# A change to a kernel

A Trainium2 kernel in Tile for eight cores. Each change is traced through the code before it is run; then its result is given, and at the end why.

## The inputs

From the reference program:

~~~python
kernel_name = 'mk_seq_preln_d1_jaxref_r4_8b9ab8'
~~~

The reference program's inputs, by name, type and shape, before any split over the cores:

~~~text
L0_attn_x: bfloat16 [2, 1024, 512]
L0_attn_Wq: bfloat16 [512, 64]
L0_attn_Wk: bfloat16 [512, 64]
L0_attn_Wv: bfloat16 [512, 128]
L0_attn_Wo: bfloat16 [128, 512]
L0_attn_Wb: bfloat16 [512, 64]
L0_attn_bb: bfloat16 [64]
L0_attn_Wd: bfloat16 [512, 64]
L0_attn_bd: bfloat16 [64]
L0_ffn_w1: bfloat16 [1408, 512]
L0_ffn_w2: bfloat16 [1408, 512]
L0_ffn_w3: bfloat16 [512, 1408]
~~~

## The kernel

This version passes the check below.

~~~python
import numpy as np
import ml_dtypes
from concourse import mybir
import concourse.bass as bass
from concourse.libnrt import PhysicalAddress, get_dma_mask_from_physical, logical_to_physical_core_id
A = mybir.AluOpType
F = mybir.ActivationFunctionType
ET = mybir.EngineType
BF = mybir.dt.bfloat16
F32 = mybir.dt.float32
F16 = mybir.dt.float16
I16 = mybir.dt.int16
U16 = mybir.dt.uint16
ALL8 = ("core_a", "core_b", "hbm")
EPS_LN = 1e-5
EPS_Q = 1e-8
NW = 1408 * 512
LEV = [64, 32, 16, 8, 4]
NLEV = len(LEV)
NCOL = 9
def input_shard_spec():
    return {
        "L0_attn_x": ("core_a", ("core_b", "hbm"), None),
        "L0_ffn_w1": (ALL8, None),
        "L0_ffn_w2": (ALL8, None),
        "L0_ffn_w3": (ALL8, None),
    }
def _tables():
    C = 128
    r = np.arange(C)[:, None]
    t = np.arange(C)[None, :]
    M = np.zeros((C, NCOL + 1, C), np.float32)
    M[:, 0] = -1.0 * (r <= t)
    for i, b in enumerate(LEV):
        mid = t // (2 * b) * 2 * b + b
        M[:, 1 + i] = -1.0 * np.where(t < mid, (r > t) & (r < mid), (r >= mid) & (r <= t))
    for j in range(3):
        M[:, 6 + j] = -1.0 * ((r <= t) & (r > 4 * (t // 4) + j))
    M[:, 9] = -1.0 * (r > t)
    mask = np.zeros((C, 3, C), np.float32)
    s = np.arange(C)[:, None]
    mask[:, 0] = (s // 4 == t // 4) & (s <= t)
    for i, b in ((1, 4), (2, 8)):
        mask[:, i] = (s // (2 * b) == t // (2 * b)) & (s % (2 * b) < b) & (t % (2 * b) >= b)
    return M.reshape(C, -1), mask.reshape(C, -1)
def kernel(tc, ins, outs):
    nc = tc.nc
    out = outs[0]
    G8 = [list(range(8))]
    x = ins["L0_attn_x"]
    M_np, mask_np = _tables()
    mt_d = nc.inline_tensor(M_np.astype(np.float16), name="mt")
    mk_d = nc.inline_tensor(mask_np.astype(np.float16), name="mk")
    id_d = nc.inline_tensor(np.eye(128, dtype=np.float32).astype(ml_dtypes.bfloat16), name="ident")
    cm_np = np.zeros((8, 128, 5), np.float32)
    for c in range(8):
        m = [1.0 if j < c % 4 else 0.0 for j in range(3)]
        cm_np[c, :] = [1 - m[1], 1 - m[2], m[0], m[1], m[2]]
    cm_d = nc.inline_tensor(cm_np, name="coremask")
    v, s, pe, gp, sy = nc.vector, nc.scalar, nc.tensor, nc.gpsimd, nc.sync
    with tc.sbuf_pool(name="sb", bufs=1) as sb, tc.psum_pool(name="ps", bufs=1) as ps:
        def T(shape, dt, name):
            return sb.tile(shape, dt, name=name)
        def P(tag, shape=None, dt=F32, name=None):
            return ps.tile(shape or [128, 512], dt, name=name or tag, tag=tag)
        MP = [(0, 4), (4, 8), (8, 11)]
        KP = [(0, 6), (6, 11)]
        gall = T([128, 8, 4], F32, "gall")
        sall = T([128, 8, 130], BF, "sall")
        w12all = [T([128, 8, (b - a) * 128], BF, f"w12all{i}") for i, (a, b) in enumerate(MP)]
        w3all = [T([128, 8, (b - a) * 64], BF, f"w3all{i}") for i, (a, b) in enumerate(KP)]
        land = [T([128, 8, 512], BF, "land0"), T([128, 8, 256], BF, "land1"), T([128, 8, 256], BF, "land2")]
        shared = [gall, sall] + w12all + w3all + land
        with tc.collective(replica_groups=G8, shared_outs=[t[:] for t in shared], sems=13) as cc, \
                tc.manual_schedule(engines={ET.PE, ET.Activation, ET.DVE, ET.SP}):
            sem = iter(cc.sems)
            def bcast(dst, src):
                h = next(sem)
                inc = cc.remote_dma_broadcast_einops(dst[:], src, remote_sem=h, repeat="R p f -> S p R f")
                cc.wait_inc(h, inc, acquire=[dst[:]])
            s.preload_act_table_set("natural_log_exp_and_others")
            x_sb = T([128, 2, 512], BF, "x_sb")
            W3 = T([128, 3, 4, 64], BF, "W3")
            Wv = T([128, 4, 128], BF, "Wv")
            Wq = T([128, 4, 64], BF, "Wq")
            stage = T([128, 4, 64], BF, "stage_wb")
            v4 = lambda nm: ins[nm][:, :].rearrange("(p a) k -> p a k", a=4)
            w12 = [T([88, 2, 512], BF, f"w{i}s") for i in (1, 2)]
            w3s = T([64, 1408], BF, "w3s")
            Mt = T([128, 1280], F16, "Mt")
            mk = T([128, 384], F16, "mk")
            wo = T([128, 512], BF, "wo")
            cm = T([128, 5], F32, "cm")
            ident = T([128, 128], BF, "ident_sb")
            brow = T([1, 128], BF, "brow")
            bst = T([1, 64], BF, "bst")
            sy.dma_start(out=x_sb[:, 0, :], in_=x[0, 0:128, :])
            sy.dma_start(out=stage[:], in_=v4("L0_attn_Wb"))
            sy.dma_start(out=x_sb[:, 1, :], in_=x[0, 128:256, :])
            sy.dma_start(out=W3[:, 1], in_=v4("L0_attn_Wd"))
            sy.dma_start(out=W3[:, 2], in_=v4("L0_attn_Wk"))
            for i, nm in enumerate(("L0_ffn_w1", "L0_ffn_w2")):
                sy.dma_start(out=w12[i][:], in_=ins[nm][:, :].rearrange("(j p) d -> p j d", j=2))
            sy.dma_start(out=Wv[:], in_=v4("L0_attn_Wv"))
            sy.dma_start(out=w3s[:], in_=ins["L0_ffn_w3"][:, :])
            sy.dma_start(out=Mt[:], in_=mt_d[:, :])
            sy.dma_start(out=Wq[:], in_=v4("L0_attn_Wq"))
            sy.dma_start(out=wo[:], in_=ins["L0_attn_Wo"][:, :])
            pid_sp = sy.partition_id()
            sy.dma_start(out=cm[:], in_=cm_d[bass.ds(pid_sp, 1), :, :].rearrange("o p f -> (o p) f"))
            gp.dma_start(out=ident[:], in_=id_d[:, :])
            gp.dma_start(out=bst[:], in_=ins["L0_attn_bb"][:].rearrange("(o k) -> o k", o=1))
            gp.dma_start(out=brow[:, 64:128], in_=ins["L0_attn_bd"][:].rearrange("(o k) -> o k", o=1))
            ones = T([128, 128], BF, "ones")
            gp.memset(ones[:], 1.0)
            onesf = T([128, 128], F32, "onesf")
            gp.memset(onesf[:], 1.0)
            neg = T([128, 128], F16, "neg")
            gp.memset(neg[:], -1.0)
            gp.tensor_scalar(out=brow[:, 0:64], in0=bst[:], scalar1=-1.0, scalar2=None, op0=A.mult)
            gp.dma_start(out=mk[:], in_=mk_d[:, :])
            kz = T([128, 516], BF, "kz")
            gp.memset(kz[:], 0.0)
            tl = T([128, 2], F32, "tl")
            gp.memset(tl[:], 1.0)
            dmy = T([128, 128], BF, "dmy")
            v.memset(dmy[:], 0.0)
            epst = T([128, 1], F32, "epst")
            v.memset(epst[:], EPS_LN)
            gpart = T([128, 4], F32, "gpart")
            v.memset(gpart[:], 0.0)
            s_send = T([128, 130], BF, "s_send")
            v.memset(s_send[:, 128:130], 0.0)
            pid_v = v.partition_id()
            base_v = (pid_v // 4) * 4
            s.activation(W3[:, 0], stage[:], F.Copy, scale=-1.0)
            def fill(dst, n):
                for _ in range(n):
                    pe.matmul(dst[:, 0:128], lhsT=dmy[:], rhs=dmy[:], start=True, stop=True)
            fill(P("b4", name="DM"), 37)
            def stats(src, tag):
                st = T([128, 6], F32, "st" + tag)
                v.bn_stats(st[:], src)
                mv = T([128, 2], F32, "mv" + tag)
                return lambda: (v.bn_aggr(mv[:], st[:]), mv)[1]
            def rstd(mv, tag):
                lv = T([128, 1], F32, "lv" + tag)
                s.activation(lv[:], mv[:, 1:2], F.Ln, bias=epst[:])
                rs = T([128, 1], F32, "rs" + tag)
                s.activation(rs[:], lv[:], F.Exp, scale=-0.5)
                return rs
            xT = T([128, 4, 256], BF, "xT")
            hx = T([128, 2, 512], BF, "hx")
            tpx = [P("b3", [128, 4, 128], BF, "tpx0"), P("b7", [128, 4, 128], BF, "tpx1")]
            TM = [P(f"b{c}", name=f"TM{c}") for c in range(2)]
            KM = P("b4", name="KM")
            V = P("b2", name="V")
            def xpose(c):
                for a in range(4):
                    pe.transpose(tpx[c][:, a, :], hx[:, c, :].rearrange("p (d a) -> p a d", a=4)[:, a, :], ident[:])
            def proj(c):
                cs = slice(c * 128, (c + 1) * 128)
                for a in range(4):
                    pe.matmul(TM[c][:, 0:192], lhsT=xT[:, a, cs], rhs=W3[:, :, a, :], start=(a == 0), stop=False)
                pe.matmul(TM[c][:, 0:128], lhsT=ones[0:1, :], rhs=brow[:, :], start=False, stop=True)
            def projv(c):
                cs = slice(c * 128, (c + 1) * 128)
                for a in range(4):
                    pe.matmul(V[:, c * 128:(c + 1) * 128], lhsT=xT[:, a, cs], rhs=Wv[:, a, :], start=(a == 0), stop=(a == 3))
            def projk(c, g, w, bias):
                cs = slice(c * 128, (c + 1) * 128)
                o = KM[c * 64:(c + 1) * 64, g * 128:(g + 1) * 128]
                for a in range(4):
                    pe.matmul(o, lhsT=w[:, a, :], rhs=xT[:, a, cs], start=(a == 0), stop=(a == 3 and not bias))
                if bias:
                    pe.matmul(o, lhsT=brow[:, 64:128], rhs=ones[0:1, :], start=False, stop=True)
            def apply(dst, src, mv, rs):
                v.tensor_scalar(out=dst, in0=src, scalar1=mv[:, 0:1], scalar2=rs[:], op0=A.subtract, op1=A.mult)
            ab = T([88, 2, 1024], BF, "ab")
            ab3 = T([64, 1408], BF, "ab3")
            def absw(dst, src):
                v.tensor_scalar(out=dst.bitcast(U16), in0=src.bitcast(U16), scalar1=0x7FFF, scalar2=None, op0=A.bitwise_and)
            raw12 = T([128, 1408], BF, "raw12")
            raw3 = T([128, 11, 64], BF, "raw3")
            tpw = {}
            def wpose(i):
                if i < 2:
                    tp = tpw[i] = P(f"b{6 - i}", [128, 4, 176], BF, f"tpw{i}")
                    for k in range(4):
                        for j in range(2):
                            pe.transpose(tp[:, k, j * 88:(j + 1) * 88], w12[i][:, j, k * 128:(k + 1) * 128], ident[0:88, 0:88])
                else:
                    tp = tpw[2] = P("b4", [128, 11, 64], BF, "tpw3")
                    for m in range(11):
                        pe.transpose(tp[:, m, :], w3s[:, m:1408:11], ident[0:64, 0:64])
            def wevac(i, p, f):
                a, b = MP[p]
                o = raw12[:, a * 128:b * 128].rearrange("p (q m w k) -> p w k q m", q=16, w=2, k=4)[:, i]
                f(o, tpw[i][:].rearrange("p k (q m) -> p k q m", m=11)[:, :, :, a:b])
            e = T([128, 2, 128], F32, "e")
            u = T([128, 2, 128], F32, "u")
            l = T([128, 2, 128], F32, "l")
            L = T([128, 2, 64], F16, "L")
            Lf = L[:].rearrange("p c k -> p (c k)")
            dtm = T([128, 2, 64], F32, "dtm")
            dk = T([128, 2, 64], F32, "dk")
            vsb = T([128, 2, 128], BF, "vsb")
            ek = T([128, 128], F32, "ek")
            uk = T([128, 128], F32, "uk")
            lk = T([128, 128], F32, "lk")
            def sp_u(dst, src):
                v.tensor_scalar(out=dst, in0=src, scalar1=1e18, scalar2=1.0, op0=A.min, op1=A.add)
            def sp_L(c):
                v.scalar_tensor_tensor(out=L[:, c], in0=TM[c][:, 0:64], scalar=6.0e4, in1=l[:, c, 0:64], op0=A.min, op1=A.max)
            def sp_d(c):
                v.tensor_tensor(out=dtm[:, c], in0=TM[c][:, 64:128], in1=l[:, c, 64:128], op=A.max)
            f0 = stats(x_sb[:, 0], "a0")
            mv0 = f0()
            f1 = stats(x_sb[:, 1], "a1")
            rs0 = rstd(mv0, "a0")
            mv1 = f1()
            rs1 = rstd(mv1, "a1")
            apply(hx[:, 0], x_sb[:, 0], mv0, rs0)
            xpose(0)
            wpose(0)
            apply(hx[:, 1], x_sb[:, 1], mv1, rs1)
            xpose(1)
            absw(ab[:, 0], w12[0][:].rearrange("p j d -> p (j d)"))
            s.copy(xT[:, :, 0:128], tpx[0][:])
            absw(ab[:, 1], w12[1][:].rearrange("p j d -> p (j d)"))
            v.tensor_copy(xT[:, :, 128:256], tpx[1][:])
            fill(TM[0], 2)
            proj(0)
            proj(1)
            for p in range(3):
                wevac(0, p, s.copy)
            absw(ab3[:], w3s[:])
            s.activation(e[:, 0], TM[0][:, 0:128], F.Exp)
            projv(0)
            projv(1)
            sp_u(u[:, 0], e[:, 0])
            s.activation(l[:, 0], u[:, 0], F.Ln)
            GP = P("b3", name="GP")
            for i in range(2):
                for k in range(8):
                    pe.matmul(GP[:, i:i + 1], lhsT=ab[:, i, k * 128:(k + 1) * 128], rhs=ones[0:88, 0:1], start=(k == 0), stop=(k == 7))
            for k in range(11):
                pe.matmul(GP[:, 2:3], lhsT=ab3[:, k * 128:(k + 1) * 128], rhs=ones[0:64, 0:1], start=(k == 0), stop=(k == 10))
            s.activation(e[:, 1], TM[1][:, 0:128], F.Exp)
            sp_L(0)
            for c in range(2):
                projk(c, 2, W3[:, 1], True)
            sp_u(u[:, 1], e[:, 1])
            s.copy(vsb[:], V[:, 0:256].rearrange("p (c d) -> p c d", c=2))
            s.activation(l[:, 1], u[:, 1], F.Ln)
            sp_d(0)
            v.tensor_copy(gpart[:, 0:3], GP[:, 0:3])
            bcast(gall, gpart[:])
            sp_L(1)
            v.tensor_tensor(out=dk[:, 0], in0=TM[0][:, 128:192], in1=dtm[:, 0], op=A.mult)
            sfx = Mt[:, 1152:1280]
            SU = P("b7", name="SU")
            pe.matmul(SU[:, 0:64], lhsT=sfx, rhs=L[:, 0, :], start=True, stop=False)
            pe.matmul(SU[:, 0:64], lhsT=neg[:], rhs=L[:, 1, :], start=False, stop=True)
            pe.matmul(SU[:, 64:128], lhsT=sfx, rhs=L[:, 1, :], start=True, stop=True)
            pe.matmul(SU[:, 128:192], lhsT=sfx, rhs=L[:, 0, :], start=True, stop=True)
            for h in range(2):
                hs = slice(h * 64, h * 64 + 64)
                pe.matmul(SU[hs, 192:193], lhsT=L[:, 0, :], rhs=neg[:, 0:1], start=True, stop=False)
                pe.matmul(SU[hs, 192:193], lhsT=L[:, 1, :], rhs=neg[:, 0:1], start=False, stop=True)
            pe.matmul(SU[64:128, 193:194], lhsT=L[:, 0, :], rhs=neg[:, 0:1], start=True, stop=True)
            sp_d(1)
            for g, w in ((1, W3[:, 2]), (0, Wq)):
                for c in range(2):
                    projk(c, g, w, False)
            v.tensor_tensor(out=dk[:, 1], in0=TM[1][:, 128:192], in1=dtm[:, 1], op=A.mult)
            es = T([128, 192], F32, "es")
            s.activation(es[:], SU[:, 0:192], F.Exp)
            s.activation(s_send[:, 128:129], SU[:, 192:193], F.Exp)
            s.activation(tl[64:128, 0:1], SU[64:128, 193:194], F.Exp)
            DA = P("b5", name="DA")
            pe.matmul(DA[:], lhsT=Lf, rhs=Mt[:, 512:1024], start=True, stop=True)
            s.activation(ek[:], KM[:, 256:384], F.Exp)
            ks = T([128, 192], BF, "ks")
            v.tensor_tensor(out=ks[:, 0:128], in0=es[:, 0:128], in1=dk[:].rearrange("p c k -> p (c k)"), op=A.mult)
            v.tensor_tensor(out=ks[:, 128:192], in0=es[:, 128:192], in1=dk[:, 0], op=A.mult)
            sp_u(uk[:], ek[:])
            ST = P("b3", name="ST")
            for h in range(2):
                hs = slice(h * 64, h * 64 + 64)
                for c in range(2):
                    pe.matmul(ST[hs, 0:128], lhsT=ks[:, c * 64:(c + 1) * 64], rhs=vsb[:, c, :], start=(c == 0), stop=(c == 1))
            pe.matmul(ST[64:128, 128:256], lhsT=ks[:, 128:192], rhs=vsb[:, 0, :], start=True, stop=True)
            E = T([128, NCOL, 128], BF, "E")
            Ef = E[:].rearrange("p n t -> p (n t)")
            s.activation(Ef[:, 512:1024], DA[:], F.Exp)
            s.activation(lk[:], uk[:], F.Ln)
            v.tensor_copy(s_send[:, 0:128], ST[:, 0:128])
            bcast(sall, s_send[:])
            D2 = P("b2", name="D2")
            pe.matmul(D2[:, 0:128], lhsT=Lf, rhs=Mt[:, 1024:1152], start=True, stop=True)
            wpose(1)
            DB = P("b7", name="DB")
            pe.matmul(DB[:], lhsT=Lf, rhs=Mt[:, 0:512], start=True, stop=True)
            qb = T([128, 128], BF, "qb")
            v.tensor_copy(qb[:], KM[:, 0:128])
            dkm = T([128, 128], F32, "dkm")
            v.tensor_tensor(out=dkm[:], in0=KM[:, 256:384], in1=lk[:], op=A.max)
            s.activation(Ef[:, 1024:1152], D2[:, 0:128], F.Exp)
            dkb = T([128, 128], BF, "dkb")
            s.activation(Ef[:, 0:512], DB[:], F.Exp)
            for p in range(3):
                wevac(1, p, s.copy)
            S0 = T([128, 128], BF, "S0")
            s.copy(S0[64:128], ST[64:128, 128:256])
            v.tensor_tensor(out=dkb[:], in0=KM[:, 128:256], in1=dkm[:], op=A.mult)
            GA = P("b3", name="GA")[:, 0:32]
            pe.matmul(GA, lhsT=onesf[:], rhs=gall[:].rearrange("p r f -> p (r f)"), start=True, stop=True)
            SC, OT, Y = {}, {}, {}
            for c in range(2):
                SC[c] = P(f"b{c}", name=f"SC{c}")
            Q = T([128, NCOL, 128], BF, "Q")
            K = T([128, NLEV, 128], BF, "K")
            def qmul(a, b):
                v.tensor_tensor(out=Q[:, a:b], in0=E[:, a:b], in1=qb[:].unsqueeze(1).to_broadcast([128, b - a, 128]), op=A.mult)
            def kmul(a, b):
                v.tensor_tensor(out=K[:, a:b], in0=E[:, 1 + a:1 + b], in1=dkb[:].unsqueeze(1).to_broadcast([128, b - a, 128]), op=A.mult)
            qmul(4, 9)
            v.tensor_copy(kz[:].rearrange("p (j s) -> p j s", s=129)[:, :, 0:128:4], dkb[:].rearrange("p (t j) -> p j t", j=4))
            kmul(3, 5)
            v.memset(SC[0][:, 384:512], 0.0)
            gam = T([128, 4], F32, "gam")
            v.tensor_reduce(out=gam[:], in_=GA.rearrange("p (r f) -> p f r", r=8), axis=mybir.AxisListType.X, op=A.add)
            inv = T([128, 4], F32, "inv")
            qmul(0, 4)
            v.tensor_scalar(out=inv[:], in0=gam[:], scalar1=1.0 / NW, scalar2=EPS_Q, op0=A.mult, op1=A.add)
            kmul(0, 3)
            v.reciprocal(inv[:], inv[:])
            q12 = T([128, 176, 2, 4], I16, "q12")
            q3 = T([128, 704], I16, "q3")
            s12 = T([128, 1408], BF, "s12")
            s3 = T([128, 704], BF, "s3")
            r12 = raw12[:].rearrange("p (i w k) -> p i w k", w=2, k=4)
            q12f = q12[:].rearrange("p i w k -> p (i w k)")
            def quant(p0, p1):
                a, b = MP[p0][0] * 16, MP[p1 - 1][1] * 16
                for w in range(2):
                    v.tensor_scalar(out=q12[:, a:b, w, :], in0=r12[:, a:b, w, :], scalar1=inv[:, w:w + 1], scalar2=1.0, op0=A.mult, op1=A.min)
                v.tensor_scalar(out=s12[:, 8 * a:8 * b], in0=q12f[:, 8 * a:8 * b], scalar1=-1.0, scalar2=None, op0=A.max)
                for i in range(p0, p1):
                    bcast(w12all[i], s12[:, MP[i][0] * 128:MP[i][1] * 128])
            quant(0, 1)
            wpose(2)
            am = T([128, 2, 512], BF, "am")
            def score_a(c):
                rows = slice(c * 64, (c + 1) * 64)
                S = SC[c]
                for j in range(4):
                    rhs = qb[rows, :] if j == 3 else Q[rows, 6 + j, :]
                    pe.matmul(S[:, 0:128], lhsT=kz[rows, j * 128:(j + 1) * 128], rhs=rhs, start=(j == 0), stop=(j == 3))
                for i, li in ((1, 4), (2, 3)):
                    pe.matmul(S[:, i * 128:(i + 1) * 128], lhsT=K[rows, li, :], rhs=Q[rows, 1 + li, :], start=True, stop=True)
            def score_b(c):
                rows = slice(c * 64, (c + 1) * 64)
                S = SC[c]
                for li in range(3):
                    b = LEV[li]
                    for p0 in range(0, 128, 2 * b):
                        pe.matmul(S[p0:p0 + b, 384 + p0 + b:384 + p0 + 2 * b], lhsT=K[rows, li, p0:p0 + b], rhs=Q[rows, 1 + li, p0 + b:p0 + 2 * b], start=True, stop=True)
            def attend(c, lo, hi):
                o = OT[c][:, 0:128]
                for i in range(lo, hi):
                    pe.matmul(o, lhsT=vsb[:, c, :], rhs=am[:, c, i * 128:(i + 1) * 128], start=(i == 0), stop=False)
            Qw = T([128, 2, 128], BF, "Qw")
            Qc = T([128, 3, 128], BF, "Qc")
            def incoming(c):
                rows = slice(c * 64, (c + 1) * 64)
                o = OT[c][:, 0:128]
                for j in (2, 1, 0):
                    rhs = Qc[rows, 2] if j == 2 else Qw[rows, j]
                    pe.matmul(o, lhsT=Sl[rows, j, :], rhs=rhs, start=False, stop=(j == 0))
            oT = T([128, 256], BF, "oT")
            def wo_mm(c):
                pe.matmul(Y[c][:], lhsT=oT[:, c * 128:(c + 1) * 128], rhs=wo[:], start=False, stop=True)
            cp = T([128, 3], F32, "cp")
            v.tensor_scalar(out=cp[:], in0=cm[:, 2:5], scalar1=tl[:, 0:1], scalar2=None, op0=A.mult)
            fill(SC[0], 8)
            score_a(0)
            score_b(0)
            for j in range(3):
                s.activation(Qc[:, j], Q[:, 0], F.Copy, scale=cp[:, j:j + 1])
            v.memset(SC[1][:, 384:512], 0.0)
            v.tensor_tensor(out=am[:, 0, 0:384], in0=SC[0][:, 0:384], in1=mk[:], op=A.mult)
            s.copy(am[:, 0, 384:512], SC[0][:, 384:512])
            s.copy(raw3[:], tpw[2][:])
            OT[0] = P("b2", name="OT0")
            score_a(1)
            score_b(1)
            Y[0] = P("b5", name="Y0")
            pe.matmul(Y[0][:], lhsT=ident[:], rhs=x_sb[:, 0, :], start=True, stop=False)
            attend(0, 0, 4)
            tt = T([128, 2], F32, "tt")
            v.tensor_tensor(out=tt[:], in0=sall[:, bass.ds(base_v + 1, 2), 128], in1=cm[:, 0:2], op=A.max)
            Sl = T([128, 3, 128], BF, "Sl")
            v.tensor_copy(Sl[:], sall[:, bass.ds(base_v, 3), 0:128])
            v.tensor_scalar(out=Qw[:, 1], in0=Qc[:, 1], scalar1=tt[:, 1:2], scalar2=None, op0=A.mult)
            v.tensor_scalar(out=Qw[:, 0], in0=Qc[:, 0], scalar1=tt[:, 0:1], scalar2=tt[:, 1:2], op0=A.mult, op1=A.mult)
            incoming(0)
            s.copy(oT[:, 0:128], OT[0][:, 0:128])
            wo_mm(0)
            v.tensor_tensor(out=am[:, 1, 0:384], in0=SC[1][:, 0:384], in1=mk[:], op=A.mult)
            s.copy(am[:, 1, 384:512], SC[1][:, 384:512])
            OT[1] = P("b4", name="OT1")
            Y[1] = P("b6", name="Y1")
            pe.matmul(Y[1][:], lhsT=ident[:], rhs=x_sb[:, 1, :], start=True, stop=False)
            attend(1, 0, 4)
            pe.matmul(OT[1][:, 0:128], lhsT=S0[64:128], rhs=Q[64:128, 0, :], start=False, stop=False)
            incoming(1)
            ysb = T([128, 2, 512], F32, "ysb")
            f0 = stats(Y[0][:], "b0")
            mv0 = f0()
            s.copy(ysb[:, 0], Y[0][:])
            rs0 = rstd(mv0, "b0")
            v.tensor_copy(oT[:, 128:256], OT[1][:, 0:128])
            wo_mm(1)
            hy = T([128, 2, 512], BF, "hy")
            x2T = T([128, 2, 4, 128], BF, "x2T")
            tpy = [P("b3", [128, 4, 128], BF, "tpy0"), P("b7", [128, 4, 128], BF, "tpy1")]
            def ypose(c):
                for a in range(4):
                    pe.transpose(tpy[c][:, a, :], hy[:, c, a * 128:(a + 1) * 128], ident[:])
            quant(1, 3)
            for h in range(2):
                hs = slice(h * 256, h * 256 + 256)
                apply(hy[:, 0, hs], ysb[:, 0, hs], mv0, rs0)
            ypose(0)
            f1 = stats(Y[1][:], "b1")
            v.tensor_copy(x2T[:, 0], tpy[0][:])
            mv1 = f1()
            s.copy(ysb[:, 1], Y[1][:])
            rs1 = rstd(mv1, "b1")
            s.preload_act_table_set("sigmoid_and_others")
            apply(hy[:, 1], ysb[:, 1], mv1, rs1)
            v.tensor_scalar(out=q3[:], in0=raw3[:].rearrange("p m h -> p (m h)"), scalar1=inv[:, 2:3], scalar2=1.0, op0=A.mult, op1=A.min)
            v.tensor_scalar(out=s3[:], in0=q3[:], scalar1=-1.0, scalar2=None, op0=A.max)
            for i in range(len(KP)):
                bcast(w3all[i], s3[:, KP[i][0] * 64:KP[i][1] * 64])
            hid = T([128, 2, 11, 128], BF, "hid")
            GR = [(0, 2), (2, 4), (4, 6), (6, 8), (8, 10), (10, 11)]
            XB = [0, 2, 5, 1]
            xn = [0]
            def up(c, g):
                m0, m1 = GR[g]
                n = m1 - m0
                X = P(f"b{XB[xn[0] % 4]}", [128, 2, 2, 128], F32, f"X{c}_{g}")
                xn[0] += 1
                for w in range(2):
                    for m in range(m0, m1):
                        pi = [i for i, (a, b) in enumerate(MP) if a <= m < b][0]
                        st8 = (MP[pi][1] - MP[pi][0]) * 8
                        wv = w12all[pi][:].rearrange("p r f -> p (r f)").rearrange("p (c s) -> p s c", s=st8)
                        for k in range(4):
                            pe.matmul(X[:, w, m - m0, :], lhsT=wv[:, (m - MP[pi][0]) * 8 + w * 4 + k, :], rhs=x2T[:, c, k, :], start=(k == 0), stop=(k == 3))
                sg = sb.tile([128, 2, 128], F32, name="sg", tag="sg", bufs=3)
                s.activation(sg[:, 0:n], X[:, 0, 0:n], F.Sigmoid)
                v.tensor_tensor(out=hid[:, c, m0:m1, :], in0=X[:, 1, 0:n], in1=sg[:, 0:n], op=A.mult)
            def down(c, d0, d1):
                for m in range(11):
                    pi = [i for i, (a, b) in enumerate(KP) if a <= m < b][0]
                    wv = w3all[pi][:].rearrange("p r (m d) -> p m r d", d=64)
                    pe.matmul(Z[c][:, d0 * 64:d1 * 64], lhsT=hid[:, c, m, :], rhs=wv[:, m - KP[pi][0], d0:d1], start=(m == 0), stop=(m == 10))
            def settle(c, d0, d1):
                v.tensor_tensor(out=zsb[:, c, d0:d1], in0=Z[c][:, d0:d1], in1=ysb[:, c, d0:d1], op=A.add)
            zsb = T([128, 2, 512], BF, "zsb")
            Z = {}
            for g in range(2):
                up(0, g)
            ypose(1)
            s.copy(x2T[:, 1], tpy[1][:])
            for g in range(2, 6):
                up(0, g)
            for g in range(2):
                up(1, g)
            Z[0] = P("b3", name="Z0")
            down(0, 0, 8)
            settle(0, 0, 512)
            for g in range(2, 6):
                up(1, g)
            Z[1] = P("b7", name="Z1")
            for h in range(2):
                down(1, 4 * h, 4 * h + 4)
                settle(1, h * 256, h * 256 + 256)
            psem = list(sem)[:6]
            ov = out[:, :, :].rearrange("b t d -> (b t) d").rearrange("(r c p) d -> c p r d", c=2, p=128)
            pieces = [(0, 0, 512), (1, 0, 256), (1, 256, 512)]
            for arm in tc.SwitchCoreId([ET.Pool, ET.SP], n=128):
                r = arm.logical % 8
                phys = [logical_to_physical_core_id(arm.logical - r + q, arm.node_id_4, trn_type="TRN2") for q in range(8)]
                masks = [get_dma_mask_from_physical(p, phys[0]) for p in phys]
                pa = PhysicalAddress.from_phys(phys[0], node_id=arm.node_id_4)
                for i, (c, d0, d1) in enumerate(pieces):
                    if r:
                        cc.remote_dma(land[i][:, r, :], zsb[:, c, d0:d1], remote_sem=psem[2 * i + (r >= 4)], pid=pa.pnc, routing_id=pa.rid, dma_engine_mask=masks[r])
                    else:
                        sy.dma_start(out=ov[c][:, 0, d0:d1], in_=zsb[:, c, d0:d1])
                        for h, (a, b) in enumerate(((1, 4), (4, 8))):
                            cc.wait_inc(psem[2 * i + h], sum(bin(masks[q]).count("1") for q in range(a, b)), acquire=[land[i][:, a:b]])
                            sy.dma_start(out=ov[c][:, a:b, d0:d1], in_=land[i][:, a:b])
~~~

## The check

Each version is built for the chip and then run in the instruction-level simulator with its race detector on. The run must end, and the outputs must be finite and agree with the reference within bounds. A version can fail by a data race, a semaphore race, a deadlock, NaN or inf, wrong values, a read of memory that it has not written, or a refusal by the build. The simulator fills memory that was never written with NaN and refuses most reads of bytes that still belong to an earlier tile. Tile gives a tile its slot at its first write; tiles of one tag take their slots in the order in which the code first writes them, while other ready work may be reordered; a deadlock over slots is found when the kernel is built. The race detector takes semaphore waits and drains, with what follows from them, as order. Queue order serves between TensorE's matmuls and transposes, except in the row-tile case below; on another engine it does not order a compute instruction's write after an earlier compute instruction's read, whatever the distance. It also counts as data races, when nothing orders them, two engines on one PSUM bank and 32-partition quadrant, reads included; two matmuls from different row tiles of one tiling mode into one bank and quadrant; and two Pool instructions in which different Q7 cores both read or both write the same 16 partitions, the cores being counted from each operand's start partition. A wait on an engine's compute instruction covers its earlier compute instructions. Most reads of SBUF or PSUM bytes last written under another tensor's name are refused, padding included.

## Change 1, to the kernel above

~~~diff
--- before.py
+++ after.py
@@ -92,8 +92,10 @@
             wo = T([128, 512], BF, "wo")
             cm = T([128, 5], F32, "cm")
             ident = T([128, 128], BF, "ident_sb")
-            brow = T([1, 128], BF, "brow")
+            brow = T([128, 128], BF, "brow")
             bst = T([1, 64], BF, "bst")
+            bdc = T([128, 1], BF, "bdc")
+            top = T([128, 128], BF, "top")
             sy.dma_start(out=x_sb[:, 0, :], in_=x[0, 0:128, :])
             sy.dma_start(out=stage[:], in_=v4("L0_attn_Wb"))
             sy.dma_start(out=x_sb[:, 1, :], in_=x[0, 128:256, :])
@@ -110,15 +112,22 @@
             sy.dma_start(out=cm[:], in_=cm_d[bass.ds(pid_sp, 1), :, :].rearrange("o p f -> (o p) f"))
             gp.dma_start(out=ident[:], in_=id_d[:, :])
             gp.dma_start(out=bst[:], in_=ins["L0_attn_bb"][:].rearrange("(o k) -> o k", o=1))
-            gp.dma_start(out=brow[:, 64:128], in_=ins["L0_attn_bd"][:].rearrange("(o k) -> o k", o=1))
+            gp.memset(brow[:], 0.0)
+            gp.dma_start(out=brow[0:1, 64:128], in_=ins["L0_attn_bd"][:].rearrange("(o k) -> o k", o=1))
+            gp.memset(top[:], 0.0)
+            gp.memset(top[0:1, :], 1.0)
             ones = T([128, 128], BF, "ones")
             gp.memset(ones[:], 1.0)
             onesf = T([128, 128], F32, "onesf")
             gp.memset(onesf[:], 1.0)
             neg = T([128, 128], F16, "neg")
             gp.memset(neg[:], -1.0)
-            gp.tensor_scalar(out=brow[:, 0:64], in0=bst[:], scalar1=-1.0, scalar2=None, op0=A.mult)
+            gp.tensor_scalar(out=brow[0:1, 0:64], in0=bst[:], scalar1=-1.0, scalar2=None, op0=A.mult)
             gp.dma_start(out=mk[:], in_=mk_d[:, :])
+            for c in range(2):
+                gp.dma_start(out=bdc[c * 64:(c + 1) * 64, :], in_=ins["L0_attn_bd"][:].rearrange("(k o) -> k o", o=1))
+            bdf = T([128, 1], F32, "bdf")
+            gp.tensor_copy(bdf[:], bdc[:])
             kz = T([128, 516], BF, "kz")
             gp.memset(kz[:], 0.0)
             tl = T([128, 2], F32, "tl")
@@ -162,18 +171,16 @@
                 cs = slice(c * 128, (c + 1) * 128)
                 for a in range(4):
                     pe.matmul(TM[c][:, 0:192], lhsT=xT[:, a, cs], rhs=W3[:, :, a, :], start=(a == 0), stop=False)
-                pe.matmul(TM[c][:, 0:128], lhsT=ones[0:1, :], rhs=brow[:, :], start=False, stop=True)
+                pe.matmul(TM[c][:, 0:128], lhsT=top[:], rhs=brow[:], start=False, stop=True)
             def projv(c):
                 cs = slice(c * 128, (c + 1) * 128)
                 for a in range(4):
                     pe.matmul(V[:, c * 128:(c + 1) * 128], lhsT=xT[:, a, cs], rhs=Wv[:, a, :], start=(a == 0), stop=(a == 3))
-            def projk(c, g, w, bias):
+            def projk(c, g, w):
                 cs = slice(c * 128, (c + 1) * 128)
                 o = KM[c * 64:(c + 1) * 64, g * 128:(g + 1) * 128]
                 for a in range(4):
-                    pe.matmul(o, lhsT=w[:, a, :], rhs=xT[:, a, cs], start=(a == 0), stop=(a == 3 and not bias))
-                if bias:
-                    pe.matmul(o, lhsT=brow[:, 64:128], rhs=ones[0:1, :], start=False, stop=True)
+                    pe.matmul(o, lhsT=w[:, a, :], rhs=xT[:, a, cs], start=(a == 0), stop=(a == 3))
             def apply(dst, src, mv, rs):
                 v.tensor_scalar(out=dst, in0=src, scalar1=mv[:, 0:1], scalar2=rs[:], op0=A.subtract, op1=A.mult)
             ab = T([88, 2, 1024], BF, "ab")
@@ -185,7 +192,7 @@
             tpw = {}
             def wpose(i):
                 if i < 2:
-                    tp = tpw[i] = P(f"b{6 - i}", [128, 4, 176], BF, f"tpw{i}")
+                    tp = tpw[i] = P(f"b{5 + i}", [128, 4, 176], BF, f"tpw{i}")
                     for k in range(4):
                         for j in range(2):
                             pe.transpose(tp[:, k, j * 88:(j + 1) * 88], w12[i][:, j, k * 128:(k + 1) * 128], ident[0:88, 0:88])
@@ -228,97 +235,106 @@
             absw(ab[:, 0], w12[0][:].rearrange("p j d -> p (j d)"))
             s.copy(xT[:, :, 0:128], tpx[0][:])
             absw(ab[:, 1], w12[1][:].rearrange("p j d -> p (j d)"))
+            wpose(1)
             v.tensor_copy(xT[:, :, 128:256], tpx[1][:])
-            fill(TM[0], 2)
             proj(0)
             proj(1)
             for p in range(3):
                 wevac(0, p, s.copy)
             absw(ab3[:], w3s[:])
             s.activation(e[:, 0], TM[0][:, 0:128], F.Exp)
+            wevac(1, 0, s.copy)
             projv(0)
             projv(1)
             sp_u(u[:, 0], e[:, 0])
             s.activation(l[:, 0], u[:, 0], F.Ln)
+            for c in range(2):
+                projk(c, 2, W3[:, 1])
+            s.activation(e[:, 1], TM[1][:, 0:128], F.Exp)
+            sp_L(0)
             GP = P("b3", name="GP")
             for i in range(2):
                 for k in range(8):
                     pe.matmul(GP[:, i:i + 1], lhsT=ab[:, i, k * 128:(k + 1) * 128], rhs=ones[0:88, 0:1], start=(k == 0), stop=(k == 7))
             for k in range(11):
                 pe.matmul(GP[:, 2:3], lhsT=ab3[:, k * 128:(k + 1) * 128], rhs=ones[0:64, 0:1], start=(k == 0), stop=(k == 10))
-            s.activation(e[:, 1], TM[1][:, 0:128], F.Exp)
-            sp_L(0)
-            for c in range(2):
-                projk(c, 2, W3[:, 1], True)
             sp_u(u[:, 1], e[:, 1])
+            s.activation(l[:, 1], u[:, 1], F.Ln)
             s.copy(vsb[:], V[:, 0:256].rearrange("p (c d) -> p c d", c=2))
-            s.activation(l[:, 1], u[:, 1], F.Ln)
             sp_d(0)
+            sp_L(1)
+            s.activation(ek[:], KM[:, 256:384], F.Exp, bias=bdf[:])
+            v.tensor_tensor(out=dk[:, 0], in0=TM[0][:, 128:192], in1=dtm[:, 0], op=A.mult)
+            sp_u(uk[:], ek[:])
             v.tensor_copy(gpart[:, 0:3], GP[:, 0:3])
             bcast(gall, gpart[:])
-            sp_L(1)
-            v.tensor_tensor(out=dk[:, 0], in0=TM[0][:, 128:192], in1=dtm[:, 0], op=A.mult)
+            sp_d(1)
+            s.activation(lk[:], uk[:], F.Ln)
             sfx = Mt[:, 1152:1280]
             SU = P("b7", name="SU")
+            pe.matmul(SU[:, 64:128], lhsT=sfx, rhs=L[:, 1, :], start=True, stop=True)
+            pe.matmul(SU[:, 128:192], lhsT=sfx, rhs=L[:, 0, :], start=True, stop=True)
             pe.matmul(SU[:, 0:64], lhsT=sfx, rhs=L[:, 0, :], start=True, stop=False)
             pe.matmul(SU[:, 0:64], lhsT=neg[:], rhs=L[:, 1, :], start=False, stop=True)
-            pe.matmul(SU[:, 64:128], lhsT=sfx, rhs=L[:, 1, :], start=True, stop=True)
-            pe.matmul(SU[:, 128:192], lhsT=sfx, rhs=L[:, 0, :], start=True, stop=True)
             for h in range(2):
                 hs = slice(h * 64, h * 64 + 64)
                 pe.matmul(SU[hs, 192:193], lhsT=L[:, 0, :], rhs=neg[:, 0:1], start=True, stop=False)
                 pe.matmul(SU[hs, 192:193], lhsT=L[:, 1, :], rhs=neg[:, 0:1], start=False, stop=True)
             pe.matmul(SU[64:128, 193:194], lhsT=L[:, 0, :], rhs=neg[:, 0:1], start=True, stop=True)
-            sp_d(1)
-            for g, w in ((1, W3[:, 2]), (0, Wq)):
-                for c in range(2):
-                    projk(c, g, w, False)
             v.tensor_tensor(out=dk[:, 1], in0=TM[1][:, 128:192], in1=dtm[:, 1], op=A.mult)
+            DA = P("b5", name="DA")
+            pe.matmul(DA[:], lhsT=Lf, rhs=Mt[:, 512:1024], start=True, stop=True)
             es = T([128, 192], F32, "es")
             s.activation(es[:], SU[:, 0:192], F.Exp)
             s.activation(s_send[:, 128:129], SU[:, 192:193], F.Exp)
             s.activation(tl[64:128, 0:1], SU[64:128, 193:194], F.Exp)
-            DA = P("b5", name="DA")
-            pe.matmul(DA[:], lhsT=Lf, rhs=Mt[:, 512:1024], start=True, stop=True)
-            s.activation(ek[:], KM[:, 256:384], F.Exp)
+            for c in range(2):
+                projk(c, 1, W3[:, 2])
             ks = T([128, 192], BF, "ks")
             v.tensor_tensor(out=ks[:, 0:128], in0=es[:, 0:128], in1=dk[:].rearrange("p c k -> p (c k)"), op=A.mult)
             v.tensor_tensor(out=ks[:, 128:192], in0=es[:, 128:192], in1=dk[:, 0], op=A.mult)
-            sp_u(uk[:], ek[:])
+            dkm = T([128, 128], F32, "dkm")
+            dkb = T([128, 128], BF, "dkb")
+            v.scalar_tensor_tensor(out=dkm[:], in0=KM[:, 256:384], scalar=bdf[:], in1=lk[:], op0=A.add, op1=A.max)
+            E = T([128, NCOL, 128], BF, "E")
+            Ef = E[:].rearrange("p n t -> p (n t)")
+            s.activation(Ef[:, 512:1024], DA[:], F.Exp)
             ST = P("b3", name="ST")
             for h in range(2):
                 hs = slice(h * 64, h * 64 + 64)
                 for c in range(2):
                     pe.matmul(ST[hs, 0:128], lhsT=ks[:, c * 64:(c + 1) * 64], rhs=vsb[:, c, :], start=(c == 0), stop=(c == 1))
             pe.matmul(ST[64:128, 128:256], lhsT=ks[:, 128:192], rhs=vsb[:, 0, :], start=True, stop=True)
-            E = T([128, NCOL, 128], BF, "E")
-            Ef = E[:].rearrange("p n t -> p (n t)")
-            s.activation(Ef[:, 512:1024], DA[:], F.Exp)
-            s.activation(lk[:], uk[:], F.Ln)
+            for c in range(2):
+                projk(c, 0, Wq)
+            D2 = P("b2", name="D2")
+            pe.matmul(D2[:, 0:128], lhsT=Lf, rhs=Mt[:, 1024:1152], start=True, stop=True)
+            GA = P("b7", name="GA")[:, 0:32]
+            pe.matmul(GA, lhsT=onesf[:], rhs=gall[:].rearrange("p r f -> p (r f)"), start=True, stop=True)
+            DB = P("b0", name="DB")
+            pe.matmul(DB[:], lhsT=Lf, rhs=Mt[:, 0:512], start=True, stop=True)
+            v.tensor_tensor(out=dkb[:], in0=KM[:, 128:256], in1=dkm[:], op=A.mult)
             v.tensor_copy(s_send[:, 0:128], ST[:, 0:128])
             bcast(sall, s_send[:])
-            D2 = P("b2", name="D2")
-            pe.matmul(D2[:, 0:128], lhsT=Lf, rhs=Mt[:, 1024:1152], start=True, stop=True)
-            wpose(1)
-            DB = P("b7", name="DB")
-            pe.matmul(DB[:], lhsT=Lf, rhs=Mt[:, 0:512], start=True, stop=True)
+            wevac(1, 1, s.copy)
+            wevac(1, 2, s.copy)
+            v.tensor_copy(kz[:].rearrange("p (j s) -> p j s", s=129)[:, :, 0:128:4], dkb[:].rearrange("p (t j) -> p j t", j=4))
             qb = T([128, 128], BF, "qb")
-            v.tensor_copy(qb[:], KM[:, 0:128])
-            dkm = T([128, 128], F32, "dkm")
-            v.tensor_tensor(out=dkm[:], in0=KM[:, 256:384], in1=lk[:], op=A.max)
+            s.copy(qb[:], KM[:, 0:128])
             s.activation(Ef[:, 1024:1152], D2[:, 0:128], F.Exp)
-            dkb = T([128, 128], BF, "dkb")
             s.activation(Ef[:, 0:512], DB[:], F.Exp)
-            for p in range(3):
-                wevac(1, p, s.copy)
             S0 = T([128, 128], BF, "S0")
             s.copy(S0[64:128], ST[64:128, 128:256])
-            v.tensor_tensor(out=dkb[:], in0=KM[:, 128:256], in1=dkm[:], op=A.mult)
-            GA = P("b3", name="GA")[:, 0:32]
-            pe.matmul(GA, lhsT=onesf[:], rhs=gall[:].rearrange("p r f -> p (r f)"), start=True, stop=True)
+            gam = T([128, 4], F32, "gam")
+            inv = T([128, 4], F32, "inv")
+            v.tensor_reduce(out=gam[:], in_=GA.rearrange("p (r f) -> p f r", r=8), axis=mybir.AxisListType.X, op=A.add)
+            cp = T([128, 3], F32, "cp")
+            v.tensor_scalar(out=cp[:], in0=cm[:, 2:5], scalar1=tl[:, 0:1], scalar2=None, op0=A.mult)
+            v.tensor_scalar(out=inv[:], in0=gam[:], scalar1=1.0 / NW, scalar2=EPS_Q, op0=A.mult, op1=A.add)
+            v.reciprocal(inv[:], inv[:])
             SC, OT, Y = {}, {}, {}
             for c in range(2):
-                SC[c] = P(f"b{c}", name=f"SC{c}")
+                SC[c] = P("b1" if c else "b5", name=f"SC{c}")
             Q = T([128, NCOL, 128], BF, "Q")
             K = T([128, NLEV, 128], BF, "K")
             def qmul(a, b):
@@ -326,16 +342,7 @@
             def kmul(a, b):
                 v.tensor_tensor(out=K[:, a:b], in0=E[:, 1 + a:1 + b], in1=dkb[:].unsqueeze(1).to_broadcast([128, b - a, 128]), op=A.mult)
             qmul(4, 9)
-            v.tensor_copy(kz[:].rearrange("p (j s) -> p j s", s=129)[:, :, 0:128:4], dkb[:].rearrange("p (t j) -> p j t", j=4))
             kmul(3, 5)
-            v.memset(SC[0][:, 384:512], 0.0)
-            gam = T([128, 4], F32, "gam")
-            v.tensor_reduce(out=gam[:], in_=GA.rearrange("p (r f) -> p f r", r=8), axis=mybir.AxisListType.X, op=A.add)
-            inv = T([128, 4], F32, "inv")
-            qmul(0, 4)
-            v.tensor_scalar(out=inv[:], in0=gam[:], scalar1=1.0 / NW, scalar2=EPS_Q, op0=A.mult, op1=A.add)
-            kmul(0, 3)
-            v.reciprocal(inv[:], inv[:])
             q12 = T([128, 176, 2, 4], I16, "q12")
             q3 = T([128, 704], I16, "q3")
             s12 = T([128, 1408], BF, "s12")
@@ -349,8 +356,9 @@
                 v.tensor_scalar(out=s12[:, 8 * a:8 * b], in0=q12f[:, 8 * a:8 * b], scalar1=-1.0, scalar2=None, op0=A.max)
                 for i in range(p0, p1):
                     bcast(w12all[i], s12[:, MP[i][0] * 128:MP[i][1] * 128])
+            qmul(0, 4)
+            kmul(0, 3)
             quant(0, 1)
-            wpose(2)
             am = T([128, 2, 512], BF, "am")
             def score_a(c):
                 rows = slice(c * 64, (c + 1) * 64)
@@ -382,34 +390,34 @@
             oT = T([128, 256], BF, "oT")
             def wo_mm(c):
                 pe.matmul(Y[c][:], lhsT=oT[:, c * 128:(c + 1) * 128], rhs=wo[:], start=False, stop=True)
-            cp = T([128, 3], F32, "cp")
-            v.tensor_scalar(out=cp[:], in0=cm[:, 2:5], scalar1=tl[:, 0:1], scalar2=None, op0=A.mult)
-            fill(SC[0], 8)
+            for c in range(2):
+                fill(SC[c][:, 384:512], 1)
             score_a(0)
             score_b(0)
             for j in range(3):
                 s.activation(Qc[:, j], Q[:, 0], F.Copy, scale=cp[:, j:j + 1])
-            v.memset(SC[1][:, 384:512], 0.0)
+            wpose(2)
             v.tensor_tensor(out=am[:, 0, 0:384], in0=SC[0][:, 0:384], in1=mk[:], op=A.mult)
             s.copy(am[:, 0, 384:512], SC[0][:, 384:512])
-            s.copy(raw3[:], tpw[2][:])
             OT[0] = P("b2", name="OT0")
+            attend(0, 0, 4)
             score_a(1)
             score_b(1)
-            Y[0] = P("b5", name="Y0")
-            pe.matmul(Y[0][:], lhsT=ident[:], rhs=x_sb[:, 0, :], start=True, stop=False)
-            attend(0, 0, 4)
             tt = T([128, 2], F32, "tt")
             v.tensor_tensor(out=tt[:], in0=sall[:, bass.ds(base_v + 1, 2), 128], in1=cm[:, 0:2], op=A.max)
             Sl = T([128, 3, 128], BF, "Sl")
             v.tensor_copy(Sl[:], sall[:, bass.ds(base_v, 3), 0:128])
             v.tensor_scalar(out=Qw[:, 1], in0=Qc[:, 1], scalar1=tt[:, 1:2], scalar2=None, op0=A.mult)
             v.tensor_scalar(out=Qw[:, 0], in0=Qc[:, 0], scalar1=tt[:, 0:1], scalar2=tt[:, 1:2], op0=A.mult, op1=A.mult)
+            Y[0] = P("b0", name="Y0")
+            pe.matmul(Y[0][:], lhsT=ident[:], rhs=x_sb[:, 0, :], start=True, stop=False)
             incoming(0)
             s.copy(oT[:, 0:128], OT[0][:, 0:128])
             wo_mm(0)
             v.tensor_tensor(out=am[:, 1, 0:384], in0=SC[1][:, 0:384], in1=mk[:], op=A.mult)
             s.copy(am[:, 1, 384:512], SC[1][:, 384:512])
+            s.copy(raw3[:], tpw[2][:])
+            quant(1, 3)
             OT[1] = P("b4", name="OT1")
             Y[1] = P("b6", name="Y1")
             pe.matmul(Y[1][:], lhsT=ident[:], rhs=x_sb[:, 1, :], start=True, stop=False)
@@ -419,26 +427,26 @@
             ysb = T([128, 2, 512], F32, "ysb")
             f0 = stats(Y[0][:], "b0")
             mv0 = f0()
+            s.copy(oT[:, 128:256], OT[1][:, 0:128])
             s.copy(ysb[:, 0], Y[0][:])
             rs0 = rstd(mv0, "b0")
-            v.tensor_copy(oT[:, 128:256], OT[1][:, 0:128])
             wo_mm(1)
+            f1 = stats(Y[1][:], "b1")
             hy = T([128, 2, 512], BF, "hy")
             x2T = T([128, 2, 4, 128], BF, "x2T")
             tpy = [P("b3", [128, 4, 128], BF, "tpy0"), P("b7", [128, 4, 128], BF, "tpy1")]
             def ypose(c):
                 for a in range(4):
                     pe.transpose(tpy[c][:, a, :], hy[:, c, a * 128:(a + 1) * 128], ident[:])
-            quant(1, 3)
+            fill(P("b5", name="DM2"), 24)
             for h in range(2):
                 hs = slice(h * 256, h * 256 + 256)
                 apply(hy[:, 0, hs], ysb[:, 0, hs], mv0, rs0)
             ypose(0)
-            f1 = stats(Y[1][:], "b1")
-            v.tensor_copy(x2T[:, 0], tpy[0][:])
             mv1 = f1()
             s.copy(ysb[:, 1], Y[1][:])
             rs1 = rstd(mv1, "b1")
+            v.tensor_copy(x2T[:, 0], tpy[0][:])
             s.preload_act_table_set("sigmoid_and_others")
             apply(hy[:, 1], ysb[:, 1], mv1, rs1)
             v.tensor_scalar(out=q3[:], in0=raw3[:].rearrange("p m h -> p (m h)"), scalar1=inv[:, 2:3], scalar2=1.0, op0=A.mult, op1=A.min)
@@ -447,7 +455,7 @@
                 bcast(w3all[i], s3[:, KP[i][0] * 64:KP[i][1] * 64])
             hid = T([128, 2, 11, 128], BF, "hid")
             GR = [(0, 2), (2, 4), (4, 6), (6, 8), (8, 10), (10, 11)]
-            XB = [0, 2, 5, 1]
+            XB = [5, 2, 1, 0]
             xn = [0]
             def up(c, g):
                 m0, m1 = GR[g]
~~~

### Trace

1. The hunks in order.
 - `brow` grows to [128,128]; new SBUF tiles `bdc`, `top` and `bdf`.
 - On Pool: `brow` and `top` are zeroed, row 0 is filled, two DMAs fill `bdc`, and a copy makes `bdf`.
 - The bias matmul of `proj` becomes K=128; `projk` loses its bias matmul.
 - `tpw0` moves to b5 and `tpw1` to b6; `wpose(1)` and `wevac(1,0)` go earlier; `fill(TM[0], 2)` goes.
 - The `projk`, GP, softplus, SU, DA and ST parts are reordered. `ek` takes `bias=bdf`; `dkm` is a `scalar_tensor_tensor`.
 - GA moves to b7, DB to b0 and SC0 to b5; `qb` moves to ACT; `gam`, `inv` and `cp` go earlier.
 - Memsets of SC columns 384:512 become matmul fills; `wpose(2)`, `raw3`, `quant(1, 3)` and Y0 (now b0) move.
 - `oT[:,128:256]` moves to ACT, `f1` goes earlier, a DM2 fill on b5 is added, and `XB` becomes [5,2,1,0].

2. Does the K=128 bias matmul read unwritten bytes? `gp.memset(brow[:], 0.0)` writes all 128 rows. The DMA then writes `brow[0:1, 64:128]` and the tensor_scalar writes `brow[0:1, 0:64]`. `top` is zeroed and `top[0:1, :]` is set to 1. The product top.T @ brow is row 0 of `brow` on every output row, the same as ones.T times the old row. Rows 1..127 contribute 0·0, with no NaN. Values hold.

3. Is there a Pool race here? The memset and the later row-0 writes both start at partition 0, so partition 0 belongs to core 0 in each, and no different core writes those 16 partitions. The DMA follows the memset on overlapping bytes, a dependency the framework tracks and gives a semaphore. The tensor_scalar's bytes (columns 0:64) are disjoint from the DMA's (64:128).

4. `bdc`: c=0 fills partitions 0:64 and c=1 fills 64:128, one element each, so the 128 rows read by `gp.tensor_copy(bdf[:], bdc[:])` are written. KM row c·64+k takes bd[k], and `bdf[c*64+k]` is bd[k]. `ek` = exp(KM+bd), and `dkm` = max(KM+bd, lk) with `lk` = ln(min(ek,1e18)+1). The old code had the bias inside KM, so the value is equal. The operands are one PSUM input, one SBUF input and an fp32 [128,1] scalar, all from partition 0. The Trainium skill's PSUM page allows VectorE at most one tensor input from PSUM and does not count pointer scalars; this form keeps to it.

5. Slots. PE, ACT, DVE and SP run in written order, so a cycle needs a reader or writer of the old tile written after the new tile's first write. Each tag in turn:
 - b5: `tpw0` is last read by the three `wevac(0,p,…)`; DA is written after that. DA is read by `Ef[:, 512:1024]`; SC0's first write is the fill, later. SC0 is last read by the copy to `am[:, 0, 384:512]`; DM2 comes later and has no reader; X0_0 follows.
 - b6: `tpw1` is read last by `wevac(1, 2)`, well before Y1.
 - b4: DM, then KM. KM's last reader is `s.copy(qb[:]…)`, before `wpose(2)`. `raw3` reads `tpw3` before `attend(1, 0, 4)` writes OT1.
 - b0: TM0's last reader is `dk[:, 0]`, before DB. DB's reader is `Ef[:, 0:512]`, before Y0. Y0's readers come before X0_3.
 - b1: TM1 is last read by `dk[:, 1]`, before `fill(SC[1]…)`. SC1's reads precede X0_2.
 - b2: V is read into `vsb` before D2. D2 is read before `attend(0, 0, 4)` writes OT0. OT0 is copied to `oT` before X0_1.
 - b3: tpx0, GP, ST, tpy0, Z0. `gpart` is copied before ST, and `S0` and `s_send` before tpy0.
 - b7: tpx1, SU, GA, tpy1, Z1. The last SU reader is the `tl` activation, before GA; `gam` reads GA before tpy1.
 Every edge points backwards.

6. Does the early GA make a cross-core cycle? GA needs `gall` from all cores. Each core's `bcast(gall, …)` depends on `gpart`, thus on GP, which PE issues well before GA. The sends need nothing after GA. The `sall` send needs ST and DVE's copy; ST precedes GA on PE. No core waits before it sends. Semaphores are taken in the order gall, sall, w12 ×3, w3 ×2, leaving 6 of 13 for `psem`, as before.

7. Are SC columns 384:512 defined? `fill(SC[c][:, 384:512], 1)` writes all 128 partitions and 128 columns with `dmy` products, which are 0. `score_b` then writes only its blocks with start=True: for b=64, rows 0:64 at columns 448:512; for b=16, rows 96:112 at 496:512. A first_mm clears bits and not data, by the skill's PSUM page, so the untouched zeros stay. The three other 128-column pieces come from `score_a`. The j=0..3 group is contiguous, so no other start clears its bits.

8. Row tiles: SC0 gets row tile 0 only and SC1 row tile 64 only, beside K=128 fills, which are another mode. OT0 likewise receives K=128 matmuls and rows 0:64; OT1 receives rows 64:128. Within each of these tiles no two row tiles of one mode meet.

9. Do other engines collide on KM's bank? ACT reads columns 256:384 for `ek`, PE writes group 1, DVE reads for `dkm`, PE writes group 0, DVE reads for `dkb`, then ACT reads for `qb`. These are accesses of one tile's bank by two engines, which the framework serializes, reads included. Each `projk` group finishes before the next start in its quadrants.

10. SU: columns 64:128 and 128:192 are whole single matmuls. Then 0:64 starts and accumulates in the next instruction, so the reorder clears no live partial. TM0 without its fill starts at `start=(a == 0)` over 0:192, which is all that is read.

11. Reads before writes in the moved code:
 - `sp_L(1)` follows `l[:, 1]`, and `sp_u(uk…)` follows `ek`.
 - `kz` follows `dkb`, and `qmul(4, 9)` follows `qb` and all three `Ef` exps.
 - `cp` follows `tl` and `cm`, and the `Qc` copies follow `qmul(0, 4)`.
 - `quant(0, 1)` follows `inv` and `wevac(1,0)`; `quant(1, 3)` follows `wevac(1, 2)`.
 - `q3` follows `raw3`, `wo_mm(1)` follows ACT's `oT[:, 128:256]`, and `f1` follows `wo_mm(1)`.

12. Weighing: no step ends in a fault. The riskiest new access is the read of SC columns 384:512 without the memset, closed by `fill(SC[c][:, 384:512], 1)`; next is SC0 on b5, closed by the earlier `s.activation(Ef[:, 512:1024], DA[:], F.Exp)`. The 2-byte-per-partition `bdc` DMAs leave a small doubt about a builder check. The forecast is a pass.

Verdict before the run: it passes the check (chance of passing: 86 in 100).

### Result

The version passed the check.

## Why change 1 passed

A near version deadlocked:

~~~text
concourse.bass_interp.DeadlockException: Deadlock detected!
Tile DA_377 (needed by I-378, InstMatmult from kernel.py::286) is waiting for a slot of tag 'b5' of pool 'ps' (bufs=1); all of that tag's slots are held by tpw1_279.
If the tiles on a line above must be live at the same time, raise bufs= for their tag or give some of them another tag.
Core 0, ins I-383, InstMatmult from kernel.py::183 deadlocked waiting for instruction I-378, InstMatmult from kernel.py::286 to start in instruction I-383
Core 0, ins I-384, InstMatmult from kernel.py::183 deadlocked waiting for instruction I-383, InstMatmult from kernel.py::183 to start in instruction I-384
[cut]
~~~

From that version to this one:

~~~diff
--- before.py
+++ after.py
@@ -193,5 +193,5 @@
             def wpose(i):
                 if i < 2:
-                    tp = tpw[i] = P(f"b{6 - i}", [128, 4, 176], BF, f"tpw{i}")
+                    tp = tpw[i] = P(f"b{5 + i}", [128, 4, 176], BF, f"tpw{i}")
                     for k in range(4):
                         for j in range(2):
~~~

The place where the near version broke is the slot of `tpw1`, because `wpose(1)` now runs before `proj(0)` while `wevac(1, 1)` and `wevac(1, 2)` stay late. With `P(f"b{5 + i}", …)`, `tpw1` sits on b6, whose next tile is Y1, first written after `wevac(1, 2)`. `tpw0` sits on b5 and is drained by the three `wevac(0, p, s.copy)` before DA's matmul.

The near version kept `f"b{6 - i}"`, so `tpw1` held b5. DA's first write on PE then waited for `wevac(1, 2)` on ACT. In ACT's written order that copy comes after `s.activation(Ef[:, 512:1024], DA[:], F.Exp)`, which needs DA: a cycle. The message names DA, tag b5 and the holder `tpw1_279`; the ACT half is read from the code. I-383 and I-384 are likely the `projk` matmuls queued behind I-378.

The kernel before the change also had `6 - i`. There `wpose(1)` came after both DA's matmul and its exp, so DA had already used and released b5.

The deciding rule is in the section on the check: a tile takes its slot at its first write. That PE and ACT keep code order is read from `tc.manual_schedule(engines={ET.PE, ET.Activation, ET.DVE, ET.SP})`. No skill page is needed.

On a chip. No chip run of this version is shown, and a pass in the simulator leaves that open.

The trace in hindsight. The forecast was right. Step 5 decided it: its test, a reader or writer of the old tile written after the new tile's first write, is exactly what the near version trips, and its b5 and b6 lines are correct.

Step 6 is false in "The sends need nothing after GA" and "No core waits before it sends". The first holds for gall and sall only. The three w12 sends and two w3 sends use `inv`, which comes from `gam`, from GA, from all cores' `gall`. No cycle follows, since each core's gall send does not depend on GA.

Step 12 ranked the SC columns first; the near run shows the slot of `tpw1` was at least as fragile. The pass settles the builder doubt over the `bdc` DMAs.

To carry over. Where the engines keep code order and a tile's first write moves earlier but its last reads stay late, check every later tile of the same tag: with bufs=1, if one is first written, and read on the draining engine, before those last reads, the slots deadlock.
